# A change to a kernel

A Trainium2 kernel in raw Bass. Each change is traced through the code before it is run; then its result is given, and at the end why.

## The inputs

From the reference program:

~~~python
kernel_name = 'mk_cond_seq_d2_seqx_r4_5d115a'
~~~

The reference program's inputs, by name, type and shape:

~~~text
x: float32 [8, 256, 256]
cond_1024: float32 [8, 256]
fside_BxSx3_0: float32 [8, 256, 3]
L0_cond_norm1_w: float32 [256]
L0_cond_qkv_w: float32 [768, 256]
L0_cond_q_norm_w: float32 [16]
L0_cond_k_norm_w: float32 [16]
L0_cond_proj_w: float32 [256, 256]
L0_cond_proj_b: float32 [256]
L0_cond_norm2_w: float32 [256]
L0_cond_w1: float32 [682, 256]
L0_cond_w3: float32 [682, 256]
L0_cond_w2: float32 [256, 682]
L0_cond_ada_w: float32 [1536, 256]
L0_cond_ada_b: float32 [1536]
L1_cond_W_mod: float32 [256, 1536]
L1_cond_b_mod: float32 [1536]
L1_cond_W_qkv: float32 [256, 3072]
L1_cond_W_out: float32 [1024, 256]
L1_cond_b_out: float32 [256]
L1_cond_W1: float32 [256, 1024]
L1_cond_b1: float32 [1024]
L1_cond_W2: float32 [1024, 256]
L1_cond_b2: float32 [256]
~~~

## The kernel

This version passes the check below. Parts that the changes do not touch are left out, as marked.

~~~python
from contextlib import ExitStack
import math
import numpy as np
import concourse.bass as bass
from concourse import mybir
F32 = mybir.dt.float32
F32R = mybir.dt.float32r
ALU = mybir.AluOpType
ACT = mybir.ActivationFunctionType
AX = mybir.AxisListType
P = 128
NB = 8
PASSES = 2 * NB
NTOK = 256
TT = NTOK // P
D = 256
FT = D // P
HEADS = 16
UNITS = HEADS // 2
# ... lines 20 to 24 left out
SCALE = [16 ** -0.5, 64 ** -0.5]
NMOD = 6 * D
BANKS = 6
RING = 12
class Count:
    def __init__(self, sem, *per):
        self.sem, self.per = sem, per if len(per) == 2 else per * 2
    def at(self, n, k):
        first = min(n, NB) * self.per[0] + max(n - NB, 0) * self.per[1]
        return max(first + k, 0)
def bcast(ap, axis, n):
    a = ap.unsqueeze(axis)
    shape = list(a.shape)
    shape[axis] = n
    return a.to_broadcast(shape)
def passes(n):
    return [n] if 0 <= n < PASSES else []
def first(n):
# ... lines 43 to 48 stand in the diff
    x_src = ins["x"].rearrange("b (t p) d -> b p t d", p=P)
    y_dst = out.rearrange("b (t p) d -> b p t d", p=P)
    gates = [nc.dram_tensor(f"gates{L}", [NB, 4 * D], F32, kind="Internal").ap() for L in range(2)]
    ctx = ExitStack()
    with ctx:
        def sb(name, shape, dt=F32):
            return ctx.enter_context(nc.sbuf_tensor(name, shape, dt))
# ... lines 56 to 59 left out
        def count(name, *per):
            return Count(sem(name), *per)
# ... lines 62 to 68 left out
        X = sb("X", [P, NB, TT, D])
        pt = sb("pt", [P, RING, 512])
        qk = sb("qk", [P, 8, 2, NTOK])
# ... lines 72 to 76 left out
        vf = area[:, :].rearrange("p (s t c) -> p s t c", s=2, t=TT)
        vz = sb("vz", [P, 2, TT, HEADS, 32])
        m2 = sb("m2", [P, 2, HEADS, 12])
        hact = sb("hact", [P, 8, NTOK])
        h = sb("h", [P, 2, FT, NTOK])
# ... lines 82 to 91 stand in the diff
        dg = sb("dg", [P, TT, D])
# ... lines 93 to 101 stand in the diff
        rinv = sb("rinv", [P, NTOK])
        hss = sb("hss", [P, TT, 32])
# ... lines 104 to 114 left out
        idsum = sb("idsum", [P, 32])
# ... lines 116 to 123 left out
        V, R = ps("V"), ps("R")
# ... lines 125 to 129 left out
        s_ident, s_zero, s_half, s_sums, s_sel, s_hot = (sem(x) for x in ("s_ident", "s_zero", "s_half", "s_sums", "s_sel", "s_hot"))
# ... lines 131 to 133 left out
        g1_in, g2_in = count("g1_in", 16), count("g2_in", 16)
        stored = sem("stored")
        st1, st2 = count("st1", 3, 2), count("st2", 3, 2)
        ms1, rs1, xn_ok, h_ok = count("ms1", 1), count("rs1", 1), count("xn_ok", 1), count("h_ok", 2)
# ... lines 138 to 149 stand in the diff
        turns, turn_of = [], {}
        def free_at(what, n, *i):
            if what == "mod":
                return mod_add, 4 * n + i[0] + 1
# ... lines 154 to 164 stand in the diff
                c, k = ((sw_ok, a_ok)[i[0] % 2], i[0] // 2 + 1) if n < NB else (a_ok, i[0] + 1)
            elif i:
                c, k = dict(qT=qka, nm=nm_ok, rb=ot_ok, qk=qraw_ok)[what], i[0] + 1
            else:
                c, k = dict(pj=(pjg_ok, 1), dn=(dng_ok, 1), xnT=(h_ok, 2), h2T=(h2_ok, 2))[what]
            return c.sem, c.at(n, k)
        def claim(pe, *name):
            i = len(turns)
            if i >= BANKS:
                free, value = free_at(*turns[i - BANKS])
                pe.wait_ge(free, value)
            turns.append(name)
            turn_of[name] = i
            return T[i % BANKS], t_full[i % BANKS]
        def filled(eng, *name):
            i = turn_of[name]
            eng.wait_ge(t_full[i % BANKS], i // BANKS + 1)
            return T[i % BANKS]
# ... lines 183 to 195 stand in the diff
            mm, tr = nc.tensor.matmul, nc.tensor.transpose
            def modulation(L):
                pe.wait_ge(c_act, L + 1)
                src = (cT, cact)[L]
                for q in range(4):
                    pe.wait_ge(mod_in[L][q // 2], 16)
                    bank, full = claim(pe, "mod", L, q)
                    for k in range(FT):
                        ins = mm(bank[0:NB, 0:384], src[:, k, :], wmod[L][:, k, 384 * q:384 * q + 384], start=(k == 0), stop=(k == FT - 1))
                    ins.then_inc(full, 1)
            def modulation_T(L):
                pe.wait_ge(mod_row, L + 1)
                bank, full = claim(pe, "modT", L)
                for j, c in enumerate([256, 384, 0, 128, 1024, 1152, 768, 896]):
                    ins = tr(bank[:, 8 * j:8 * j + 8], modr[:, c:c + P], ident[0:NB, 0:NB])
                ins.then_inc(full, 1)
            def turned(name, n, src, ok):
                pe.wait_ge(ok.sem, ok.at(n, 1))
                bank, full = claim(pe, name, n)
# ... lines 215 to 218 left out
                ins.then_inc(full, 1)
            def q_and_k(n, t):
                pe.wait_ge(wqkv_in[0], 16)
                pe.wait_ge(h_ok.sem, h_ok.at(n, 2))
                bank, full = claim(pe, "qk", n, t)
                for k in range(FT):
                    ins = mm(bank[:, :], h[:, n % 2, k, t * P:(t + 1) * P], wqkv[0][:, k, 0:512], start=(k == 0), stop=(k == FT - 1))
                ins.then_inc(full, 1)
            def stack_T(n, i):
                pe.wait_ge(st_ok.sem, st_ok.at(n, 2))
                bank, full = claim(pe, "qT", n, i)
# ... lines 230 to 233 left out
                ins.then_inc(full, 1)
            def unit_qk(n, u):
                pe.wait_ge(wqkv_in[1], 16)
                pe.wait_ge(h_ok.sem, h_ok.at(n, 2))
                bank, full = claim(pe, "q1", n, u)
                for q in range(2):
                    c = q * 1024 + u * P
# ... lines 241 to 246 stand in the diff
                if n < NB:
                    for t in range(TT):
                        for k in range(FT):
                            ins = mm(bank[:, t * D:(t + 1) * D], h[:, n % 2, k, t * P:(t + 1) * P], wqkv[0][:, k, 512:768], start=(k == 0), stop=(k == FT - 1))
                else:
                    t, c = i % 2, 2048 + 512 * (i // 2)
# ... lines 253 to 268 stand in the diff
            def maxima_T(n, half):
                pe.wait_ge(max_ok.sem, max_ok.at(n, 8 * half + 8))
                bank, full = claim(pe, "nm", n, half)
# ... lines 272 to 288 stand in the diff
            def weigh_first(n, g):
                pe.wait_ge(v_ok.sem, v_ok.at(n, 2))
                pe.wait_ge(ex_ok.sem, ex_ok.at(n, 8 * g + 8))
                pe.wait_ge(o_ok.sem, o_ok.at(n, g))
                if g == 0:
                    pe.wait_ge(rc_ok.sem, rc_ok.at(n, 0))
                for hh in range(2):
                    for kt in range(TT):
                        for q in range(4):
                            hd = 8 * g + 2 * q + hh
                            mm(V[32 * q:32 * q + 32, 0:NTOK], vz[:, n % 2, kt, hd, :], prob(n, hd)[:, kt * NTOK:(kt + 1) * NTOK],
                               start=(hh + kt == 0), stop=(hh + kt == 2))
                for hh in range(2):
                    for kt in range(TT):
                        for q in range(4):
                            ins = mm(R[32 * q:32 * q + 32, 0:NTOK], oh0[:, 2 * g + hh, :], prob(n, 8 * g + 2 * q + hh)[:, kt * NTOK:(kt + 1) * NTOK],
                                     start=(g + hh + kt == 0), stop=(g + hh + kt == 3))
# ... lines 306 to 339 stand in the diff
                        ins = mm(bank[:, t * D:(t + 1) * D], osb[:, o_tile(n, k), t * P:(t + 1) * P], wo[L][:, k, :], start=(k == 0), stop=(k == KO[L] - 1))
                ins.then_inc(full, 1)
            def hidden(n, i):
                L = n // NB
                pe.wait_ge(ffn_in[L], 16 * (3 - L))
                pe.wait_ge(h2_ok.sem, h2_ok.at(n, 2))
                bank, full = claim(pe, "hid", n, i)
# ... lines 347 to 351 left out
                ins.then_inc(full, 1)
            def down(n):
                L = n // NB
                pe.wait_ge(a_ok.sem, a_ok.at(n, a_ok.per[L]))
                bank, full = claim(pe, "dn", n)
                for t in range(TT):
                    for k in range(HID[L]):
                        ins = mm(bank[:, t * D:(t + 1) * D], hact[:, k, t * P:(t + 1) * P], w2[L][:, k, :], start=(k == 0), stop=(k == HID[L] - 1))
                ins.then_inc(full, 1)
            pe.wait_ge(s_ident, 2)
# ... lines 362 to 401 stand in the diff
                    if u == 2:
# ... lines 403 to 419 stand in the diff
                            modulation_T(1)
                    if u == 4:
                        for m in first(n):
                            weigh_first(m, 0)
                        for m in first(f):
                            q_and_k(m, 0)
                            q_and_k(m, 1)
                    if u == 5:
# ... lines 428 to 434 stand in the diff
                            hidden(m, 1)
                        for m in second(b):
                            for i in range(4):
                                hidden(m, i)
                    if u == 7:
# ... lines 440 to 445 stand in the diff
            for L in range(2):
                sp.dma_start(bmod[L], ins[("ada_b", "b_mod")[L]].partition_broadcast(NB)).then_inc(const_in, 16)
# ... lines 448 to 450 left out
                if L == 0:
# ... lines 452 to 458 left out
                    sp.dma_start(X[:, 0, :, :], x_src[0]).then_inc(x_in[0], 16)
                    sp.dma_start(wqkv[0][:, :, :], ins["qkvT0"].rearrange("p (k n) -> p k n", k=FT)).then_inc(wqkv_in[0], 16)
                    sp.dma_start(X[:, 1, :, :], x_src[1]).then_inc(x_in[1], 16)
# ... lines 462 to 466 left out
            for s in range(2, NB):
                sp.dma_start(X[:, s, :, :], x_src[s]).then_inc(x_in[s], 16)
# ... lines 469 to 477 left out
            for n in range(1, PASSES + 2):
                for m in passes(n - 1):
                    sp.wait_ge(dng_ok.sem, dng_ok.at(m, 0))
                    sp.wait_ge(x2b_ok.sem, x2b_ok.at(m, 0))
                    L = m // NB
# ... lines 483 to 486 left out
                for m in second(n - 2):
                    sp.wait_ge(y_ok.sem, y_ok.at(m, 1))
                    sp.dma_start(y_dst[m - NB], X[:, m - NB, :, :]).then_inc(stored, 16)
# ... lines 490 to 495 left out
        def _(pool):
            g = nc.gpsimd
            g.memset(ident[:, :], 0.0).then_inc(s_ident, 1)
# ... lines 499 to 504 left out
            g.memset(vz[:, :, :, :, :], 0.0).then_inc(s_zero, 1)
# ... lines 506 to 512 left out
            def gated_bias(n):
# ... lines 514 to 518 left out
                g.tensor_tensor(X[:, n % NB, :, :], X[:, n % NB, :, :], bcast(g1[:, 0, :], 1, TT), ALU.add).then_inc(xr_ok.sem, 1)
            def add_projected(n):
                pool.wait_ge(xr_ok.sem, xr_ok.at(n, 1))
                pool.wait_ge(pjg_ok.sem, pjg_ok.at(n, 1))
                g.tensor_tensor(X[:, n % NB, :, :], X[:, n % NB, :, :], pg[:, :, :], ALU.add).then_inc(x2_ok.sem, 1)
            def gated_bias2(n):
# ... lines 525 to 527 left out
                g.tensor_tensor(X[:, n % NB, :, :], X[:, n % NB, :, :], bcast(g2[:, 1, :], 1, TT), ALU.add).then_inc(x2b_ok.sem, 1)
            def add_down(n):
# ... lines 530 to 535 left out
                g.tensor_tensor(X[:, n % NB, :, :], X[:, n % NB, :, :], dg[:, :, :], ALU.add).then_inc(y_ok.sem, 1)
            def cos_part(n, t):
# ... lines 538 to 542 left out
                g.tensor_tensor(o4, i4, bcast(cs[:, TT * n + t, 0, :, :], 2, HEADS), ALU.mult).then_inc(m1_ok.sem, 1)
            def head_norm(n, t):
# ... lines 545 to 563 stand in the diff
                    if u == 2:
                        for m in passes(d):
                            add_down(m)
                    if u == 4:
                        for m in passes(b):
# ... lines 569 to 581 left out
        def _(act):
            a = nc.scalar
            act.wait_ge(trig_red, 1)
# ... lines 585 to 597 stand in the diff
                for ft in range(FT):
                    a.activation(dst[:, ft, :], bank[:, ft * NTOK:(ft + 1) * NTOK], ACT.Identity,
                                 bias=ab[:, n // NB, j + 2 + ft, n % NB:n % NB + 1], scale=ab[:, n // NB, j + ft, n % NB:n % NB + 1]).then_inc(ok.sem, 1)
            def raw_heads(n, t):
                bank = filled(act, "qk", n, t)
                act.wait_ge(hss_ok.sem, hss_ok.at(n, t))
                act.wait_ge(a_ok.sem, a_ok.at(n - 4, 2))
                a.activation(sq[:, :], bank[:, :], ACT.Square, scale=0.25).then_inc(sq_ok.sem, 1)
                act.wait_ge(qf_ok.sem, qf_ok.at(n - 1, t + 1))
                a.copy(qraw[:, t, :], bank[:, :]).then_inc(qraw_ok.sem, 1)
            def heads_T(n, i):
                bank = filled(act, "qT", n, i)
# ... lines 610 to 616 stand in the diff
                    act.wait_ge(s_zero, 3)
                    for hh in range(2):
                        for t in range(TT):
                            ins = a.copy(vz[:, n % 2, t, :, :].rearrange("p (u h) c -> p u h c", h=2)[:, :, hh, 16 * hh:16 * hh + 16],
                                         bank[:, t * D:(t + 1) * D].rearrange("p (u h c) -> p u h c", h=2, c=16)[:, :, hh, :])
                        ins.then_inc(v_ok.sem, 1)
                else:
                    a.copy(vf[:, n % 2, i % 2, 512 * (i // 2):512 * (i // 2) + 512], bank[:, :]).then_inc(v_ok.sem, 1)
            def keep_maxima(n, half):
                bank = filled(act, "nm", n, half)
                a.copy(nmT[:, half, :], bank[:, 0:NTOK]).then_inc(nm_ok.sem, 1)
            def exps(n, u):
                if (n, u) == (0, 0):
# ... lines 630 to 643 stand in the diff
                for j in range(2):
                    ins = a.activation(hact[:, 2 * i + j, :], bank[:, j * NTOK:(j + 1) * NTOK], ACT.Gelu, bias=b1c[:, 2 * i + j:2 * i + j + 1])
                ins.then_inc(a_ok.sem, 1)
# ... lines 647 to 669 stand in the diff
                    if u == 1:
                        for m in first(e):
                            heads_T(m, 0)
                            heads_T(m, 1)
                    if u == 2:
# ... lines 675 to 689 stand in the diff
                            keep_weighed(m, 0)
                        for m in first(f):
                            raw_heads(m, 0)
                            raw_heads(m, 1)
                    if u == 5:
# ... lines 695 to 701 stand in the diff
                    if u == 7:
                        for m in first(b):
# ... lines 704 to 706 left out
        def _(dve):
# ... lines 708 to 721 left out
            sa, ca, kt = ang[:, 1, :, :], ang[:, 0, :, :], kk[:, 0, :, :]
            step(v.tensor_scalar(kt, sa, 1 / (2 * math.pi), magic, ALU.mult, ALU.add))
            step(v.tensor_scalar(kt, kt, magic, None, ALU.subtract))
            for c in (c1, c2, c3):
                step(v.scalar_tensor_tensor(out=sa, in0=kt, scalar=-c, in1=sa, op0=ALU.mult, op1=ALU.add))
            pi = 3.1415925
            step(v.tensor_scalar(sa, sa, pi, -pi, ALU.min, ALU.max))
            step(v.tensor_scalar(ca, sa, math.pi / 2, None, ALU.add))
            step(v.tensor_scalar(kt, ca, pi, -2 * math.pi, ALU.is_gt, ALU.mult))
# ... lines 731 to 747 stand in the diff
            v.tensor_scalar(cact[:, :, :], cact[:, :, :], 0.5, None, ALU.mult).then_inc(c_act, 2)
            def tables():
                dve.wait_ge(trig_sin, 1)
                step(v.tensor_scalar(kk[:, 1, :, :], trig[:, 1, :, :], -1.0, None, ALU.mult))
# ... lines 752 to 759 left out
            def modulation(L):
                for q in range(4):
                    bank = filled(dve, "mod", L, q)
                    v.tensor_tensor(modr[:, 384 * q:384 * q + 384], bank[0:NB, 0:384], bmod[L][:, 384 * q:384 * q + 384], ALU.add).then_inc(mod_add, 1)
# ... lines 764 to 770 left out
            def modulation_T(L):
                bank = filled(dve, "modT", L)
                for j in range(8):
                    src, to = bank[:, 8 * j:8 * j + 8], ab[:, L, j, :]
# ... lines 775 to 782 left out
            def norm_stats(n, src, st, ag, ms, st_ok_, ms_ok):
                L = n // NB
# ... lines 785 to 793 left out
                if L == 0:
                    v.tensor_tensor(ms, ag[:, :, 0], ag[:, :, 0], ALU.mult).then_inc(st_ok_.sem, 1)
                    dve.wait_ge(st_ok_.sem, st_ok_.at(n, 3))
                    v.scalar_tensor_tensor(out=ms, in0=ms, scalar=EPS[0], in1=ag[:, :, 1], op0=ALU.add, op1=ALU.add).then_inc(ms_ok.sem, 1)
                else:
                    v.tensor_scalar(ms, ag[:, :, 1], EPS[1], None, ALU.add).then_inc(ms_ok.sem, 1)
# ... lines 800 to 816 left out
            def norm2_stats(n):
                dve.wait_ge(x2_ok.sem, x2_ok.at(n, 1))
                norm_stats(n, X[:, n % NB, :, :], stat2, aggr2, msq2[:, :], st2, ms2)
            def norm2(n):
                dve.wait_ge(rs2.sem, rs2.at(n, 1))
                dve.wait_ge(h2_ok.sem, h2_ok.at(n, 0))
                normed(n, xn2, X[:, n % NB, :, :], aggr2, rstd2, xn2_ok)
            def maxima(n, u):
# ... lines 825 to 838 stand in the diff
                v.tensor_reduce(hss[:, t, :], sq[:, :].rearrange("p (h d) -> p h d", d=16), AX.X, ALU.add).then_inc(hss_ok.sem, 1)
            def sin_part(n, t):
# ... lines 841 to 848 left out
            def rotate(n, t):
# ... lines 850 to 852 left out
                v.tensor_tensor(f3, f3, m2[:, :, :, :].rearrange("p q h d -> p (q h) d"), ALU.add).then_inc(qf_ok.sem, 1)
            def scale_heads(n, t):
                dve.wait_ge(qf_ok.sem, qf_ok.at(n, t + 1))
                dve.wait_ge(hr_ok.sem, hr_ok.at(n, t + 1))
                dve.wait_ge(qka.sem, qka.at(n, 0))
# ... lines 858 to 864 stand in the diff
                dve.wait_ge(o_ok.sem, o_ok.at(n, 2 * j + 2))
                to = osb[:, o_tile(n, 2 * j):o_tile(n, 2 * j) + 2, :].rearrange("p a b -> p (a b)")
                v.tensor_tensor(to, to, bank[:, :], ALU.mult).then_inc(ot_ok.sem, 1)
            def gate_projected(n):
                bank = filled(dve, "pj", n)
                dve.wait_ge(x2_ok.sem, x2_ok.at(n, 0))
                dve.wait_ge(g1_in.sem, g1_in.at(n, 16))
                v.tensor_tensor(pg[:, :, :], bank[:, :].rearrange("p (t d) -> p t d", t=TT), bcast(g1[:, 1, :], 1, TT), ALU.mult).then_inc(pjg_ok.sem, 1)
            def gate_down(n):
                bank = filled(dve, "dn", n)
                dve.wait_ge(y_ok.sem, y_ok.at(n, 0))
                dve.wait_ge(g2_in.sem, g2_in.at(n, 16))
                v.tensor_tensor(dg[:, :, :], bank[:, :].rearrange("p (t d) -> p t d", t=TT), bcast(g2[:, 0, :], 1, TT), ALU.mult).then_inc(dng_ok.sem, 1)
# ... lines 878 to 884 stand in the diff
                v.scalar_tensor_tensor(out=hact[:, 2 * p:2 * p + 2, :].rearrange("p a b -> p (a b)"), in0=bank[:, :], scalar=0.5, in1=t1[:, p % 2, :],
                                       op0=ALU.mult, op1=ALU.mult).then_inc(a_ok.sem, 1)
            dve.wait_ge(s_half, 1)
            dve.wait_ge(const_in, 16 * 8)
            modulation(0)
# ... lines 890 to 926 stand in the diff
                    if u == 3:
                        for m in passes(b):
# ... lines 929 to 987 left out
    arrays, ins = {}, {}
# ... lines 989 to 991 left out
        ins[name] = nc.dram_tensor(f"in_{name}", a.shape, _mybir.dt.from_np(a.dtype), kind="ExternalInput").ap()
# ... lines 993 to 996 left out
~~~

## The check

Each version is built for the chip and then run in the instruction-level simulator with its race detector on. The run must end, and the outputs must be finite and agree with the reference within bounds. A version can fail by a data race, a semaphore race, a deadlock, NaN or inf, wrong values, a read of memory that it has not written, or a refusal by the build. The simulator fills memory that was never written with NaN and refuses most reads of bytes that still belong to an earlier tile. The race detector takes semaphore waits and drains, with what follows from them, as order. Queue order serves between TensorE's matmuls and transposes, except in the row-tile case below; on another engine it does not order a compute instruction's write after an earlier compute instruction's read, whatever the distance. It also counts as data races, when nothing orders them, two engines on one PSUM bank and 32-partition quadrant, reads included; two matmuls from different row tiles of one tiling mode into one bank and quadrant; and two Pool instructions in which different Q7 cores both read or both write the same 16 partitions, the cores being counted from each operand's start partition. A wait on an engine's compute instruction covers its earlier compute instructions. Most reads of SBUF or PSUM bytes last written under another tensor's name are refused, padding included.

## Change 1, to the kernel above

~~~diff
--- before.py
+++ after.py
@@ -43,6 +43,8 @@
     return [n] if 0 <= n < NB else []
 def second(n):
     return [n] if NB <= n < PASSES else []
+def coming(n):
+    return first(n + 2) + second(n + 1)
 def unit_at(n, v):
     return [(m, v % UNITS) for m in passes(n + v // UNITS)]
 def build(nc, ins, out):
@@ -82,10 +84,10 @@
         h2 = sb("h2", [P, FT, NTOK])
         xn = sb("xn", [P, TT, D])
         xn2 = sb("xn2", [P, TT, D])
-        th = sb("th", [P, 2, 512])
+        th = sb("th", [P, 512])
+        qk1 = sb("qk1", [P, 2, 2, 2, NTOK], F32R)
         t1 = sb("t1", [P, 2, 512])
         sq = t1[:, 1, :]
-        pair = vz[:, 0, :, :, :].rearrange("p t h c -> p (t h c)").rearrange("p (s c) -> p s c", s=4)
         g1 = sb("g1", [P, 2, D])
         g2 = sb("g2", [P, 2, D])
         pg = sb("pg", [P, TT, D])
@@ -93,9 +95,9 @@
         cs = sb("cs", [P, NB * TT, 2, 2, 16])
         ident = sb("ident", [P, P])
         sel0 = sb("sel0", [P, 4, P], F32R)
-        sel1 = sb("sel1", [P, UNITS, P], F32R)
         oh0 = sb("oh0", [P, 4, 32])
-        oh1 = sb("oh1", [P, UNITS, 64])
+        negm, negb = sb("negm", [P, 2, TT]), sb("negb", [P, 2, 2, TT])
+        rsum, rinv1 = sb("rsum", [P, 2, 2, TT]), sb("rinv1", [P, 2, 2, TT])
         rb0 = sb("rb0", [P, 2, P])
         nm = sb("nm", [P, 2, TT, P])
         nmT = sb("nmT", [P, 2, NTOK], F32R)
@@ -138,12 +140,13 @@
         ms2, rs2, xn2_ok, h2_ok = count("ms2", 1), count("rs2", 1), count("xn2_ok", 1), count("h2_ok", 2)
         sq_ok, qraw_ok, hss_ok, hr_ok = count("sq_ok", 2, 0), count("qraw_ok", 2, 0), count("hss_ok", 2, 0), count("hr_ok", 2, 0)
         m1_ok, m2_ok, qf_ok, st_ok = count("m1_ok", 2, 0), count("m2_ok", 2, 0), count("qf_ok", 2, 0), count("st_ok", 2, 0)
-        qka, qkd = count("qka", 4), count("qkd", 0, 4)
+        qka, qkd = count("qka", 4, 8), count("qkd", 0, 8)
         v_ok = count("v_ok", 2, 4)
-        max_ok, nm_ok, ex_ok = count("max_ok", 16), count("nm_ok", 2), count("ex_ok", 16)
-        pair_ok = count("pair_ok", 0, 16)
+        max_ok, nm_ok, ex_ok = count("max_ok", 16, 8), count("nm_ok", 2, 0), count("ex_ok", 16)
+        bias_ok, rd_ok, pn_ok = count("bias_ok", 0, 8), count("rd_ok", 0, 8), count("pn_ok", 0, 16)
+        pta_ok, ptd_ok = count("pta_ok", 0, 8), count("ptd_ok", 0, 8)
         av_full, o_ok = count("av_full", 2, 8), count("o_ok", 2, 8)
-        rc_ok, ot_ok = count("rc_ok", 1), count("ot_ok", 1, 4)
+        rc_ok, ot_ok = count("rc_ok", 1, 0), count("ot_ok", 1, 0)
         xr_ok, pjg_ok, x2_ok, x2b_ok = count("xr_ok", 1), count("pjg_ok", 1), count("x2_ok", 1), count("x2b_ok", 0, 1)
         tanh_ok, sw_ok, a_ok = count("tanh_ok", 3, 0), count("sw_ok", 3, 0), count("a_ok", 3, 4)
         dng_ok, y_ok = count("dng_ok", 1), count("y_ok", 1)
@@ -154,11 +157,13 @@
             if what == "modT":
                 return mod_ab, n + 1
             if what == "s1":
-                c, k = max_ok, 2 * i[0] + i[1] + 1
+                c, k = (max_ok if n < NB else ex_ok), 2 * i[0] + i[1] + 1
+            elif what == "pT":
+                c, k = (pta_ok, ptd_ok)[i[1]], i[0] + 1
             elif what == "s2":
                 c, k = ex_ok, 2 * i[0] + i[1] + 1
             elif what == "q1":
-                c, k = (qkd if i[0] % 2 else qka), i[0] // 2 + 1
+                c, k = qkd, i[0] + 1
             elif what == "v":
                 c, k = v_ok, 2 if n < NB else i[0] + 1
             elif what == "hid":
@@ -183,13 +188,17 @@
         def bank_of(*name):
             return T[turn_of[name] % BANKS]
         def tile_of(n, hd):
-            if n < NB:
-                return slice(32 * (hd % 4), 32 * (hd % 4) + 32), 4 * (n % 2) + hd // 4
-            return slice(64 * (hd % 2), 64 * (hd % 2) + 64), hd // 2
+            return slice(32 * (hd % 4), 32 * (hd % 4) + 32), 4 * (n % 2) + hd // 4
+        def unit_tiles(u):
+            return qk1[:, u % 2, 0, :, :], qk1[:, u % 2, 1, :, :]
         def o_tile(n, i):
             return 8 + 2 * (n % 2) + i if n < NB else (UNITS * (n - NB) + i) % RING
         def prob(n, hd):
             return pt[:, (HEADS * n + hd) % RING, :]
+        def weight(hd):
+            return pt[:, (8 + hd % 6) % RING, :]
+        def weight_T(hd):
+            return pt[:, 2 + hd % 4, :]
         block = ctx.enter_context(nc.Block())
         @block.tensor
         def _(pe):
@@ -241,6 +250,27 @@
                     for k in range(FT):
                         ins = mm(bank[:, q * NTOK:(q + 1) * NTOK], wqkv[1][:, k, c:c + P], h[:, n % 2, k, :], start=(k == 0), stop=(k == FT - 1))
                 ins.then_inc(full, 1)
+            def unit_scores(n, u):
+                pe.wait_ge(qka.sem, qka.at(n, u + 1))
+                pe.wait_ge(qkd.sem, qkd.at(n, u + 1))
+                banks = [claim(pe, "s1", n, u, hh) for hh in range(2)]
+                high, low = unit_tiles(u)
+                for t in range(TT):
+                    for j, (x, y) in enumerate([(high, high), (low, high), (high, low)]):
+                        for hh in range(2):
+                            r = slice(64 * hh, 64 * hh + 64)
+                            ins = mm(banks[hh][0][:, t * NTOK:(t + 1) * NTOK], x[r, 0, t * P:(t + 1) * P], y[r, 1, :], start=(j == 0), stop=(j == 2))
+                            if t == TT - 1 and j == 2:
+                                ins.then_inc(banks[hh][1], 1)
+            def turn_weights(n, u):
+                for hh in range(2):
+                    pe.wait_ge(pn_ok.sem, pn_ok.at(n, 2 * u + hh + 1))
+                    bank, full = claim(pe, "pT", n, u, hh)
+                    src = weight(2 * u + hh)
+                    for kt in range(TT):
+                        for t in range(TT):
+                            ins = tr(bank[:, kt * NTOK + t * P:kt * NTOK + (t + 1) * P], src[:, t * NTOK + kt * P:t * NTOK + (kt + 1) * P], ident[:, :])
+                    ins.then_inc(full, 1)
             def values(n, i):
                 pe.wait_ge(h_ok.sem, h_ok.at(n, 2))
                 bank, full = claim(pe, "v", n, i)
@@ -253,16 +283,12 @@
                     for k in range(FT):
                         ins = mm(bank[:, :], h[:, n % 2, k, t * P:(t + 1) * P], wqkv[1][:, k, c:c + 512], start=(k == 0), stop=(k == FT - 1))
                 ins.then_inc(full, 1)
-            def scores(n, u, units):
-                if n < NB:
-                    pe.wait_ge(qka.sem, qka.at(n, u // 2 + 1))
-                else:
-                    c = qkd if u % 2 else qka
-                    pe.wait_ge(c.sem, c.at(n, u // 2 + 1))
-                banks = [claim(pe, "s1", n, u + i // 2, i % 2) for i in range(2 * units)]
+            def scores(n, j):
+                pe.wait_ge(qka.sem, qka.at(n, j + 1))
+                banks = [claim(pe, "s1", n, 2 * j + i // 2, i % 2) for i in range(4)]
                 for t in range(TT):
                     for i, (bank, full) in enumerate(banks):
-                        r, tile = tile_of(n, 2 * u + i)
+                        r, tile = tile_of(n, 4 * j + i)
                         ins = mm(bank[:, t * NTOK:(t + 1) * NTOK], qk[r, tile, 0, t * P:(t + 1) * P], qk[r, tile, 1, :], start=True, stop=True)
                         if t == TT - 1:
                             ins.then_inc(full, 1)
@@ -272,17 +298,16 @@
                 for t in range(TT):
                     ins = tr(bank[:, t * P:(t + 1) * P], nm[:, half, t, :], ident[:, :])
                 ins.then_inc(full, 1)
-            def scores_T(n, u, units):
-                half = u // 4
+            def scores_T(n, j):
+                half = j // 2
                 pe.wait_ge(nm_ok.sem, nm_ok.at(n, half + 1))
-                banks = [claim(pe, "s2", n, u + i // 2, i % 2) for i in range(2 * units)]
+                banks = [claim(pe, "s2", n, 2 * j + i // 2, i % 2) for i in range(4)]
                 for i, (bank, _) in enumerate(banks):
-                    r, _ = tile_of(n, 2 * u + i)
-                    sel = sel0[r, (2 * u + i) // 4, :] if n < NB else sel1[r, u, :]
-                    mm(bank[:, :], sel, bcast(nmT[r, half, :], 1, 2), start=True, stop=False)
+                    r, _ = tile_of(n, 4 * j + i)
+                    mm(bank[:, :], sel0[r, j, :], bcast(nmT[r, half, :], 1, 2), start=True, stop=False)
                 for kt in range(TT):
                     for i, (bank, full) in enumerate(banks):
-                        r, tile = tile_of(n, 2 * u + i)
+                        r, tile = tile_of(n, 4 * j + i)
                         ins = mm(bank[:, kt * NTOK:(kt + 1) * NTOK], qk[r, tile, 1, kt * P:(kt + 1) * P], qk[r, tile, 0, :], start=False, stop=(kt == TT - 1))
                         if kt == TT - 1:
                             ins.then_inc(full, 1)
@@ -306,34 +331,28 @@
                 ins.then_inc(av_full.sem, 1)
             def weigh_second(n, u):
                 pe.wait_ge(v_ok.sem, v_ok.at(n, 2 if u < 4 else 4))
-                pe.wait_ge(ex_ok.sem, ex_ok.at(n, 2 * u + 2))
+                pe.wait_ge(pta_ok.sem, pta_ok.at(n, u + 1))
+                pe.wait_ge(ptd_ok.sem, ptd_ok.at(n, u + 1))
                 pe.wait_ge(o_ok.sem, o_ok.at(n, u))
-                if u == 0:
-                    pe.wait_ge(rc_ok.sem, rc_ok.at(n, 0))
                 for kt in range(TT):
                     for hh in range(2):
                         hd = 2 * u + hh
-                        mm(V[64 * hh:64 * hh + 64, 0:NTOK], vf[:, n % 2, kt, 64 * hd:64 * hd + 64], prob(n, hd)[:, kt * NTOK:(kt + 1) * NTOK],
-                           start=(kt == 0), stop=(kt == TT - 1))
-                pe.wait_ge(pair_ok.sem, pair_ok.at(n, 2 * u + 2))
-                for hh in range(2):
-                    ins = mm(R[64 * hh:64 * hh + 64, 0:NTOK], oh1[:, u, :], pair[:, (2 * u + hh) % 4, :], start=(u == 0), stop=(u == UNITS - 1))
+                        ins = mm(V[64 * hh:64 * hh + 64, 0:NTOK], vf[:, n % 2, kt, 64 * hd:64 * hd + 64], weight_T(hd)[:, kt * NTOK:(kt + 1) * NTOK],
+                                 start=(kt == 0), stop=(kt == TT - 1))
                 ins.then_inc(av_full.sem, 1)
             def spread(n, j):
                 pe.wait_ge(rc_ok.sem, rc_ok.at(n, 1))
                 bank, full = claim(pe, "rb", n, j)
                 for i in range(2):
-                    if n < NB:
-                        ins = mm(bank[:, i * NTOK:(i + 1) * NTOK], rb0[:, i, :], rinv[:, :], start=True, stop=True)
-                    else:
-                        for hh in range(2):
-                            r = slice(64 * hh, 64 * hh + 64)
-                            ins = mm(bank[r, i * NTOK:(i + 1) * NTOK], sel1[r, 2 * j + i, 0:64].bitcast(F32), rinv[r, :], start=True, stop=True)
+                    ins = mm(bank[:, i * NTOK:(i + 1) * NTOK], rb0[:, i, :], rinv[:, :], start=True, stop=True)
                 ins.then_inc(full, 1)
             def project(n):
                 L = n // NB
                 pe.wait_ge(wo_in[L], 16)
-                pe.wait_ge(ot_ok.sem, ot_ok.at(n, ot_ok.per[L]))
+                if L == 0:
+                    pe.wait_ge(ot_ok.sem, ot_ok.at(n, 1))
+                else:
+                    pe.wait_ge(o_ok.sem, o_ok.at(n, UNITS))
                 bank, full = claim(pe, "pj", n)
                 for t in range(TT):
                     for k in range(KO[L]):
@@ -362,40 +381,37 @@
             modulation(0)
             modulation_T(0)
             pe.wait_ge(s_zero, 2)
-            pe.wait_ge(s_sel, 3)
+            pe.wait_ge(s_sel, 2)
             pe.wait_ge(s_hot, 2)
             for n in range(-2, PASSES + 2):
                 b, d, e, f = n - 1, n - 2, n + 1, n + 2
                 for u in range(UNITS):
+                    if u == 0:
+                        for m in first(b):
+                            weigh_first(m, 1)
+                    for m, v in unit_at(n, u + 2):
+                        for m in second(m):
+                            unit_scores(m, v)
                     for m in second(n):
-                        scores_T(m, u, 1)
+                        turn_weights(m, u)
                     for m in first(n):
                         if u % 2 == 0:
-                            scores_T(m, u, 2)
-                    for m, v in unit_at(n, u + 6):
-                        for m in second(m):
-                            scores(m, v, 1)
+                            scores_T(m, u // 2)
                     for m, v in unit_at(n, u + 5):
                         for m in first(m):
                             if u % 2:
-                                scores(m, v, 2)
-                    for m, v in unit_at(n, u + 7):
+                                scores(m, v // 2)
+                    for m, v in unit_at(n, u + 3):
                         for m in second(m):
                             unit_qk(m, v)
-                    for m, v in unit_at(n, u - 1):
-                        for m in second(m):
-                            weigh_second(m, v)
                     if u == 0:
-                        for m in first(b):
-                            weigh_first(m, 1)
                         for m in first(d):
                             down(m)
                     if u == 1:
                         for m in second(d):
                             down(m)
-                        for m in passes(b):
-                            for j in range(ot_ok.per[m // NB]):
-                                spread(m, j)
+                        for m in first(b):
+                            spread(m, 0)
                         for m in first(e):
                             stack_T(m, 0)
                             stack_T(m, 1)
@@ -403,17 +419,17 @@
                         for m in first(e):
                             stack_T(m, 2)
                             stack_T(m, 3)
-                        for m in passes(n):
+                        for m in first(n):
                             maxima_T(m, 1)
                         for m in first(e):
                             values(m, 0)
                         for m in passes(b):
                             project(m)
-                    if 2 <= u <= 5:
+                    if u >= 4:
                         for m in second(e):
-                            values(m, u - 2)
+                            values(m, u - 4)
                     if u == 3:
-                        for m in passes(f):
+                        for m in coming(n):
                             turned("xnT", m, xn, xn_ok)
                         if n == -1:
                             modulation(1)
@@ -428,7 +444,7 @@
                         for m in passes(b):
                             turned("h2T", m, xn2, xn2_ok)
                     if u == 6:
-                        for m in passes(e):
+                        for m in first(e):
                             maxima_T(m, 0)
                         for m in first(b):
                             hidden(m, 0)
@@ -440,6 +456,9 @@
                         for m in first(b):
                             for i in range(2, 6):
                                 hidden(m, i)
+                    for m, v in unit_at(n, u - 1):
+                        for m in second(m):
+                            weigh_second(m, v)
         @block.sync
         def _(sp):
             sp.dma_start(cT[:, :, :], ins["cT"].rearrange("p (k b) -> p k b", k=FT)).then_inc(const_in, 16)
@@ -545,19 +564,11 @@
                 pool.wait_ge(hss_ok.sem, hss_ok.at(n, t + 1))
                 pool.wait_ge(st_ok.sem, st_ok.at(n - 1, t + 1))
                 g.tensor_tensor(hr[:, t, :], hss[:, t, :], mhalf[:, :], ALU.pow).then_inc(hr_ok.sem, 1)
-            def pair_up(n, u):
-                for hh in range(2):
-                    pool.wait_ge(ex_ok.sem, ex_ok.at(n, 2 * u + hh + 1))
-                    pool.wait_ge(av_full.sem, av_full.at(n, u - 1))
-                    p = prob(n, 2 * u + hh)
-                    g.tensor_tensor(pair[:, (2 * u + hh) % 4, :], p[:, 0:NTOK], p[:, NTOK:2 * NTOK], ALU.add).then_inc(pair_ok.sem, 1)
             for n in range(-2, PASSES + 2):
                 b, d, f = n - 1, n - 2, n + 2
                 for u in range(UNITS):
-                    for m in second(n):
-                        pair_up(m, u)
                     if u == 1:
-                        for m in passes(f):
+                        for m in coming(n):
                             spread1(m)
                         for m in passes(b):
                             gated_bias(m)
@@ -585,13 +596,12 @@
             a.activation(trig[:, :, :, :], ang[:, :, :, :], ACT.Sin).then_inc(trig_sin, 1)
             act.wait_ge(const_in, 16 * 8)
             a.activation(cact[:, :, :], cT[:, :, :], ACT.Tanh, scale=0.5).then_inc(c_tanh, 1)
-            act.wait_ge(s_sums, 3)
+            act.wait_ge(s_sums, 2)
             for q in range(4):
                 ins = a.copy(rb0[:, :, 32 * q:32 * q + 32].rearrange("p g (h d) -> p g h d", d=16),
                              bcast(ident[:, 32 * q:32 * q + 4].rearrange("p (g h) -> p g h", g=2), 3, 16))
             ins.then_inc(s_sel, 1)
             a.copy(sel0[:, :, :], bcast(idsum[:, 8:12], 2, P)).then_inc(s_sel, 1)
-            a.copy(sel1[:, :, :], bcast(idsum[:, 0:8], 2, P)).then_inc(s_sel, 1)
             def modulated(n, name, dst, ok, j):
                 bank = filled(act, name, n)
                 act.wait_ge(mod_ab, n // NB + 1)
@@ -610,7 +620,7 @@
                 a.copy(qk[:, 4 * (n % 2) + i, :, :].rearrange("p q c -> p (q c)"), bank[:, :]).then_inc(qka.sem, 1)
             def unit_heads(n, u):
                 bank = filled(act, "q1", n, u)
-                a.copy(qk[:, u, :, :].rearrange("p q c -> p (q c)"), bank[:, :]).then_inc(qka.sem, 1)
+                a.copy(unit_tiles(u)[0].rearrange("p q c -> p (q c)"), bank[:, :]).then_inc(qka.sem, 1)
             def keep_values(n, i):
                 bank = filled(act, "v", n, i)
                 if n < NB:
@@ -630,14 +640,30 @@
                     act.wait_ge(mod_ab, 2)
                 for hh in range(2):
                     bank = filled(act, "s2", n, u, hh)
-                    a.activation(prob(n, 2 * u + hh), bank[:, :], ACT.Exp, scale=SCALE[n // NB]).then_inc(ex_ok.sem, 1)
+                    a.activation(prob(n, 2 * u + hh), bank[:, :], ACT.Exp, scale=SCALE[0]).then_inc(ex_ok.sem, 1)
+            def unit_exps(n, u):
+                act.wait_ge(bias_ok.sem, bias_ok.at(n, u + 1))
+                if n == NB and u == 2:
+                    act.wait_ge(av_full.sem, av_full.at(NB - 1, 2))
+                for hh in range(2):
+                    bank = filled(act, "s1", n, u, hh)
+                    for t in range(TT):
+                        c = slice(t * NTOK, (t + 1) * NTOK)
+                        ins = a.activation(weight(2 * u + hh)[:, c], bank[:, c], ACT.Exp, bias=negb[:, u % 2, hh, t:t + 1], scale=SCALE[1],
+                                           accum_out=rsum[:, u % 2, hh, t:t + 1])
+                    ins.then_inc(ex_ok.sem, 1)
+            def keep_turned(n, u):
+                bank = filled(act, "pT", n, u, 0)
+                if n == NB and u < 2:
+                    act.wait_ge(av_full.sem, av_full.at(NB - 1, 2))
+                a.copy(weight_T(2 * u), bank[:, :]).then_inc(pta_ok.sem, 1)
             def keep_weighed(n, i):
                 act.wait_ge(av_full.sem, av_full.at(n, i + 1))
                 a.copy(osb[:, o_tile(n, i), :], V[:, 0:NTOK]).then_inc(o_ok.sem, 1)
             def gate(n, p):
                 bank = filled(act, "hid", n, 2 * p)
-                act.wait_ge(sw_ok.sem, sw_ok.at(n, p - 1))
-                a.activation(th[:, p % 2, :], bank[:, :], ACT.Tanh, scale=0.5).then_inc(tanh_ok.sem, 1)
+                act.wait_ge(sw_ok.sem, sw_ok.at(n, p))
+                a.activation(th[:, :], bank[:, :], ACT.Tanh, scale=0.5).then_inc(tanh_ok.sem, 1)
             def gelu(n, i):
                 act.wait_ge(b1_in, 16)
                 bank = filled(act, "hid", n, i)
@@ -647,23 +673,25 @@
             for n in range(-2, PASSES + 2):
                 b, d, e, f = n - 1, n - 2, n + 1, n + 2
                 for u in range(UNITS):
+                    if u == 7:
+                        for m in second(b):
+                            for i in range(4):
+                                gelu(m, i)
+                    for m, v in unit_at(n, u - 2):
+                        for m in second(m):
+                            keep_weighed(m, v)
                     for m in second(n):
-                        exps(m, u)
+                        keep_turned(m, u)
+                    for m, v in unit_at(n, u + 2):
+                        for m in second(m):
+                            unit_exps(m, v)
+                    for m, v in unit_at(n, u + 3):
+                        for m in second(m):
+                            unit_heads(m, v)
                     for m in first(n):
                         if u % 2 == 0:
                             exps(m, u)
                             exps(m, u + 1)
-                    if u == 7:
-                        for m in second(b):
-                            for i in range(4):
-                                gelu(m, i)
-                    for m, v in unit_at(n, u + 7):
-                        for m in second(m):
-                            if v % 2 == 0:
-                                unit_heads(m, v)
-                    for m, v in unit_at(n, u - 1):
-                        for m in second(m):
-                            keep_weighed(m, v)
                     if u == 0:
                         for m in first(b):
                             keep_weighed(m, 1)
@@ -675,15 +703,15 @@
                         for m in first(e):
                             heads_T(m, 2)
                             heads_T(m, 3)
-                        for m in passes(n):
+                        for m in first(n):
                             keep_maxima(m, 1)
                         for m in first(e):
                             keep_values(m, 0)
-                    if 2 <= u <= 5:
+                    if u >= 4:
                         for m in second(e):
-                            keep_values(m, u - 2)
+                            keep_values(m, u - 4)
                     if u == 3:
-                        for m in passes(f):
+                        for m in coming(n):
                             modulated(m, "xnT", h[:, m % 2, :, :], h_ok, 0)
                     if u == 4:
                         for m in first(n):
@@ -695,7 +723,7 @@
                         for m in passes(b):
                             modulated(m, "h2T", h2, h2_ok, 4)
                     if u == 6:
-                        for m in passes(e):
+                        for m in first(e):
                             keep_maxima(m, 0)
                         for m in first(b):
                             gate(m, 0)
@@ -731,17 +759,13 @@
             step(v.tensor_tensor(ca, ca, kt, ALU.add))
             v.tensor_scalar(ca, ca, pi, -pi, ALU.min, ALU.max).then_inc(trig_red, 1)
             dve.wait_ge(s_ident, 2)
-            v.tensor_tensor(idsum[:, 0:8], ident[:, 0:8], ident[:, 64:72], ALU.add).then_inc(s_sums, 1)
             v.tensor_tensor(idsum[:, 12:16], ident[:, 0:4], ident[:, 32:36], ALU.add).then_inc(s_sums, 1)
             v.tensor_tensor(idsum[:, 16:20], ident[:, 64:68], ident[:, 96:100], ALU.add)
-            v.memset(oh0[:, :, :], 0.0)
-            v.memset(oh1[:, :, :], 0.0).then_inc(s_hot, 1)
+            v.memset(oh0[:, :, :], 0.0).then_inc(s_hot, 1)
             dve.wait_ge(s_hot, 1)
             v.tensor_tensor(idsum[:, 8:12], idsum[:, 12:16], idsum[:, 16:20], ALU.add).then_inc(s_sums, 1)
             for i in range(4):
-                v.memset(oh0[:, i, :].rearrange("p (a c) -> p a c", c=4)[:, :, i], 1.0)
-            for i in range(UNITS):
-                ins = v.memset(oh1[:, i, :].rearrange("p (a c) -> p a c", c=8)[:, :, i], 1.0)
+                ins = v.memset(oh0[:, i, :].rearrange("p (a c) -> p a c", c=4)[:, :, i], 1.0)
             ins.then_inc(s_hot, 1)
             dve.wait_ge(c_tanh, 1)
             step(v.scalar_tensor_tensor(out=cact[:, :, :], in0=cact[:, :, :], scalar=1.0, in1=cT[:, :, :], op0=ALU.add, op1=ALU.mult))
@@ -825,14 +849,38 @@
                 dve.wait_ge(s_zero, 1)
                 for hh in range(2):
                     hd = 2 * u + hh
-                    col = 32 * (hd % 4) + hd // 4 if n < NB else 64 * hh + u
+                    col = 32 * (hd % 4) + hd // 4
                     bank = filled(dve, "s1", n, u, hh)
                     if u % 4 == 0 and hh == 0:
                         dve.wait_ge(nm_ok.sem, nm_ok.at(n - 1, u // 4 + 1))
                     v.tensor_reduce(nm[:, u // 4, :, col], bank[:, :].rearrange("p (t k) -> p t k", t=TT), AX.X, ALU.max, negate=True).then_inc(max_ok.sem, 1)
+            def unit_maxima(n, u):
+                dve.wait_ge(bias_ok.sem, bias_ok.at(n, u))
+                for hh in range(2):
+                    bank = filled(dve, "s1", n, u, hh)
+                    ins = v.tensor_reduce(negm[:, hh, :], bank[:, :].rearrange("p (t k) -> p t k", t=TT), AX.X, ALU.max, negate=True)
+                ins.then_inc(max_ok.sem, 1)
+                dve.wait_ge(max_ok.sem, max_ok.at(n, u + 1))
+                v.tensor_scalar(negb[:, u % 2, :, :], negm[:, :, :], SCALE[1], None, ALU.mult).then_inc(bias_ok.sem, 1)
+            def normalise_weights(n, u):
+                dve.wait_ge(ex_ok.sem, ex_ok.at(n, 2 * u + 2))
+                v.reciprocal(rinv1[:, u % 2, :, :], rsum[:, u % 2, :, :]).then_inc(rd_ok.sem, 1)
+                dve.wait_ge(rd_ok.sem, rd_ok.at(n, u + 1))
+                for hh in range(2):
+                    for t in range(TT):
+                        x = weight(2 * u + hh)[:, t * NTOK:(t + 1) * NTOK]
+                        ins = v.tensor_scalar(x, x, rinv1[:, u % 2, hh, t:t + 1], None, ALU.mult)
+                    ins.then_inc(pn_ok.sem, 1)
+            def keep_turned(n, u):
+                bank = filled(dve, "pT", n, u, 1)
+                if n == NB and u < 2:
+                    dve.wait_ge(av_full.sem, av_full.at(NB - 1, 2))
+                v.tensor_copy(weight_T(2 * u + 1), bank[:, :]).then_inc(ptd_ok.sem, 1)
             def unit_heads(n, u):
-                bank = filled(dve, "q1", n, u)
-                v.tensor_copy(qk[:, u, :, :].rearrange("p q c -> p (q c)"), bank[:, :]).then_inc(qkd.sem, 1)
+                high, low = unit_tiles(u)
+                dve.wait_ge(qka.sem, qka.at(n, u + 1))
+                v.tensor_tensor(low.rearrange("p q c -> p (q c)"), bank_of("q1", n, u)[:, :],
+                                high.bitcast(F32).rearrange("p q c -> p (q c)"), ALU.subtract).then_inc(qkd.sem, 1)
             def head_sums(n, t):
                 dve.wait_ge(sq_ok.sem, sq_ok.at(n, t + 1))
                 dve.wait_ge(hr_ok.sem, hr_ok.at(n - 1, t + 1))
@@ -858,7 +906,7 @@
                 v.tensor_tensor(stack[:, t, :, :, 0:16].rearrange("p q h c -> p (q h) c"), m1[:, t, :].rearrange("p (h d) -> p h d", d=16),
                                 bcast(hr[:, t, :], 2, 16), ALU.mult).then_inc(st_ok.sem, 1)
             def invert(n):
-                dve.wait_ge(av_full.sem, av_full.at(n, av_full.per[n // NB]))
+                dve.wait_ge(av_full.sem, av_full.at(n, 2))
                 v.reciprocal(rinv[:, :], R[:, 0:NTOK]).then_inc(rc_ok.sem, 1)
             def normalise(n, j):
                 bank = filled(dve, "rb", n, j)
@@ -878,7 +926,7 @@
             def swiglu(n, p):
                 dve.wait_ge(tanh_ok.sem, tanh_ok.at(n, p + 1))
                 dve.wait_ge(gates_out[1], 16)
-                v.scalar_tensor_tensor(out=t1[:, p % 2, :], in0=th[:, p % 2, :], scalar=1.0, in1=bank_of("hid", n, 2 * p)[:, :],
+                v.scalar_tensor_tensor(out=t1[:, p % 2, :], in0=th[:, :], scalar=1.0, in1=bank_of("hid", n, 2 * p)[:, :],
                                        op0=ALU.add, op1=ALU.mult).then_inc(sw_ok.sem, 1)
                 bank = filled(dve, "hid", n, 2 * p + 1)
                 dve.wait_ge(sw_ok.sem, sw_ok.at(n, p + 1))
@@ -890,37 +938,40 @@
             for n in range(-2, PASSES + 2):
                 b, d, e, f = n - 1, n - 2, n + 1, n + 2
                 for u in range(UNITS):
-                    for m, w in unit_at(n, u + 6):
+                    for m, w in unit_at(n, u + 1):
                         for m in second(m):
-                            maxima(m, w)
+                            normalise_weights(m, w)
+                    for m, w in unit_at(n, u + 2):
+                        for m in second(m):
+                            unit_maxima(m, w)
+                    for m in second(n):
+                        keep_turned(m, u)
+                    for m, w in unit_at(n, u + 3):
+                        for m in second(m):
+                            unit_heads(m, w)
                     for m, w in unit_at(n, u + 5):
                         for m in first(m):
                             if u % 2:
                                 maxima(m, w)
                                 maxima(m, w + 1)
-                    for m, w in unit_at(n, u + 7):
-                        for m in second(m):
-                            if w % 2:
-                                unit_heads(m, w)
                     if u == 0:
                         for m in first(e):
                             scale_heads(m, 1)
-                        for m in passes(f):
+                        for m in coming(n):
                             norm1_stats(m)
                         if n == -2:
                             modulation_T(0)
-                        for m in passes(b):
+                        for m in first(b):
                             invert(m)
                         for m in first(d):
                             gate_down(m)
                     if u == 1:
                         for m in second(d):
                             gate_down(m)
-                        for m in passes(b):
-                            for j in range(ot_ok.per[m // NB]):
-                                normalise(m, j)
+                        for m in first(b):
+                            normalise(m, 0)
                     if u == 2:
-                        for m in passes(f):
+                        for m in coming(n):
                             norm1(m)
                         if n == -2:
                             tables()
~~~

### Trace

1. Diff, in order.
 - Helpers: `coming(n)` gives passes n+2 of the first half and n+1 of the second.
 - Buffers: `th` loses a slot; `sel1`, `oh1` and `pair` go; `qk1` (F32R), `negm`, `negb`, `rsum` and `rinv1` come.
 - Counts: `qka` 4/8, `qkd` 0/8, `max_ok` 16/8, `nm_ok`, `rc_ok` and `ot_ok` 0 in the second half; `pair_ok` replaced by `bias_ok`, `rd_ok`, `pn_ok`, `pta_ok`, `ptd_ok`. `ex_ok` stays 16.
 - `free_at`: second-half "s1" freed by `ex_ok`, "pT" by `pta_ok`/`ptd_ok`, "q1" by `qkd`.
 - Tiles: `weight` in `pt` slots 8-11, 0, 1; `weight_T` in slots 2-5.
 - PE: `unit_scores`, `turn_weights`, new `weigh_second`, reordered slots.
 - Pool: `pair_up` goes.
 - ACT: `unit_exps`, `keep_turned`, `gate` wait, reordered slots.
 - DVE: `unit_maxima`, `normalise_weights`, `keep_turned`, `unit_heads`, setup trimmed.

2. Space. Removed per partition: `sel1` 8·128·4 = 4096, `oh1` 8·64·4 = 2048, half of `th` 2048, together 8192 B. Added: `qk1` 2·2·2·256·4 = 8192, small tiles 16+32+32+32 = 112 B. The growth is about a hundred bytes; the total cannot be formed from the printed lines.

3. Setup. `s_sums` now gets two increments, with the last on `idsum[:, 8:12]`, and ACT waits for 2. `s_sel` gets two, and PE waits for 2. `s_hot` gets 1 from the memset and 1 from the last ones-column, and PE waits for 2. These agree.

4. Does the single `th` get overwritten early? `gate(n, p)` waits `sw_ok.at(n, p)`, reached when the first `swiglu` op of p-1 has read `th`. For p = 0 the value is the whole of the earlier pass. Closed.

5. `low` in DVE `unit_heads` reads the q1 bank by `bank_of`, without `filled`. Its wait `qka.at(n, u + 1)` follows ACT's copy, which waited for `t_full`, so the bank is full and ACT has left it. The bank frees on `qkd`, after both readers. Closed. `unit_scores` writes two row tiles (partitions 0-63, 64-127) into two different banks, which is what the Trainium skill's PSUM page asks of row tiles. Within one bank, group t = 0 ends before t = 1 starts. Closed.

6. `negb[v%2]`: DVE writes unit v after `normalise_weights(v-1)` waited `ex_ok.at(n, 2v)`, so on a steady pass the exps of v-2 have read it. `rinv1` of unit w: DVE's `max_ok` wait inside an intervening `unit_maxima` covers the earlier `tensor_scalar` reads. Closed.

7. `weight_T` slots recur every two units. ACT's `keep_weighed(u-2)` waits for `weigh_second(u-2)` before `keep_turned(u)`; DVE's wait on pT(u,1) covers PE's earlier `weigh_second(u-2)`. At the boundary, n = 8 and u < 2 wait `av_full.at(7, 2)`. Closed. `weight` slots recur every three units; `keep_turned(u)` before `unit_exps(u+2)` shows that PE turned unit u-1. Closed.

8. The boundary between passes 7 and 8. `ex_ok` is one semaphore for `exps` and `unit_exps`; values assume all of pass 7's sixteen come before pass 8's. At n = 7, `unit_at(n, u + 2)` with u = 6 gives (8, 0). ACT's order in that slot is `unit_exps(8,0)`, then `unit_heads(8,1)` (u+3 = 9), then `exps(7,6)` and `exps(7,7)`. So can the count be misread? Before the slot the value is 7·16 + 12 = 124. `unit_exps(8,0)` takes it to 126. Pass 7's last four would take it to 130.

9. What waits on it? PE in the same slot, n = 7, u = 6:
 - `unit_scores(8,0)`: claims s1(8,0,0), s1(8,0,1).
 - `turn_weights`: none, as `second(7)` is empty.
 - `scores_T(7, 3)`: claims s2(7,6,0), s2(7,6,1), s2(7,7,0), s2(7,7,1).
 - `scores`: u is even, and `first(8)` is empty; no claim.
 - `unit_qk(8,1)`: claims q1(8,1).
 The q1 claim is the seventh in a row, and BANKS = 6, so `turns[i - BANKS]` is s1(8,0,0). `free_at` returns `ex_ok` with k = 2·0+0+1, and `at(8, 1)` = 8·16 + 1 = 129.

10. Can 129 be reached? The count stands at 126 after `unit_exps(8,0)`. The next increments on `ex_ok` are from `exps(7,6)` (127, 128) and `exps(7,7)` (129, 130). On ACT these stand behind `unit_heads(8,1)`, whose `filled(act, "q1", n, u)` waits for the full semaphore of q1(8,1). That is incremented by the last matmul of `unit_qk(8,1)`, which PE issues only after its claim's wait for 129. No other printed line increments `ex_ok`. PE waits for ACT's later exps, and ACT waits for PE's q1 bank: a cycle, on every schedule, since each engine waits in its own program order.

11. Could the run escape by the `unit_heads` work being elsewhere? DVE's `unit_heads(8,1)` waits `qka.at(8, 2)`, itself behind ACT's copy, so it adds no progress. The `s2` matmuls have been issued, so data for `exps(7,6)` is ready, but ACT is stopped ahead of them.

12. Does something earlier fail? `unit_qk(8,0)` at u = 5 and its copy need only `h_ok` for pass 8, made at u = 3 through `coming(7) = [8]`, and weights. `qka.at(8, 1)` = 33 comes after pass 7's four at n = 6. `maxima(7,6)` and `maxima(7,7)` are done at n = 7, u = 1, before `unit_maxima(8,0)` at u = 6, so `max_ok` keeps its order. `unit_exps(8,0)` writes slots 8 and 9, which held heads 4 and 5 of pass 7; `weigh_first(7,0)` read them at u = 4, and ACT's `keep_weighed(7,0)` waited for that. No earlier fault appears.

13. Weighing. The out-of-order `ex_ok` count also lets waits such as s2(7,6,0)'s 125 be met too soon, but the run would stop before such a reuse is claimed. The cycle in step 10 is certain and stands first: the forecast is that the run stops at n = 7, u = 6, with PE waiting for `ex_ok` 129 and ACT waiting for q1(8,1).

Verdict before the run: it deadlocks (chance of passing: 4 in 100).

### Result

The version deadlocked.

~~~text
DeadlockException: Deadlock detected!
simulate(): machine quiescent with 29 timeline(s) still parked — deadlock:
  core 0 I-2524: parked on SemWait { wait: SyncWait { sync_type: semaphore, id: 170, ant_name: Some("ex_ok"), wait_mode: sem_ge_imm, wait_value: Some(129), wait_reg: None }, receive_overhead_ns: 29 }
  core 0 I-6228: parked on SemWait { wait: SyncWait { sync_type: semaphore, id: 187, ant_name: Some("dng_ok"), wait_mode: sem_ge_imm, wait_value: Some(7), wait_reg: None }, receive_overhead_ns: 0 }
  core 0 I-6520: parked on SemWait { wait: SyncWait { sync_type: semaphore, id: 149, ant_name: Some("ms1"), wait_mode: sem_ge_imm, wait_value: Some(10), wait_reg: None }, receive_overhead_ns: 35 }
  core 0 I-7332: parked on SemWait { wait: SyncWait { sync_type: semaphore, id: 101, ant_name: Some("t_full1"), wait_mode: sem_ge_imm, wait_value: Some(70), wait_reg: None }, receive_overhead_ns: 8 }
[cut]
~~~

## Trying a fix

Step 10 found this: I-2524 is PE's parked `ex_ok` wait for 129. ACT must run pass 7's last `exps` before `unit_exps(8,0)` and `unit_heads(8,1)`. Separately, `unit_exps(9,0)` reuses slot 9 without waiting for `turn_weights(8,6)` on head 13; units 0 and 1 need that wait.

~~~diff
--- before.py
+++ after.py
@@ -644,4 +644,6 @@
             def unit_exps(n, u):
                 act.wait_ge(bias_ok.sem, bias_ok.at(n, u + 1))
+                if n > NB and u < 2:
+                    filled(act, "pT", n - 1, u + 6, 1)
                 if n == NB and u == 2:
                     act.wait_ge(av_full.sem, av_full.at(NB - 1, 2))
@@ -683,4 +685,8 @@
                     for m in second(n):
                         keep_turned(m, u)
+                    for m in first(n):
+                        if u % 2 == 0:
+                            exps(m, u)
+                            exps(m, u + 1)
                     for m, v in unit_at(n, u + 2):
                         for m in second(m):
@@ -689,8 +695,4 @@
                         for m in second(m):
                             unit_heads(m, v)
-                    for m in first(n):
-                        if u % 2 == 0:
-                            exps(m, u)
-                            exps(m, u + 1)
                     if u == 0:
                         for m in first(b):
~~~

Pass 7's four increments now bring `ex_ok` to 128 before `unit_exps(8,0)` makes 129 and 130; the banks that its `s2` claims need are freed in slots 4 and 5, so the cycle is gone. The added wait asks for PE's second transpose bank of the same slot, whose claim needs nothing later from ACT. No space or count changes. The main risk is a hidden fault in left-out lines, or another ordering in the second half that the deadlock concealed. Chance of passing: 76 in 100.

The patched version passed the check.

The run confirms that the cycle is gone; the version was not run on a chip. The reorder of `exps` cures the deadlock at the cost of `unit_exps(8,0)` now standing behind pass 7's last `exps`. The added `pT` wait was not tested alone, so the code, not the run, speaks for it. It also holds back the first head's write, where only the second needs it; a rotation over passes in `weight` would avoid that.

## Why change 1 failed

The rule comes from the code: `at` turns a pass and a step into one cumulative count, so every engine that shares a semaphore between passes must finish one pass's increments before the next pass's. Each engine also waits in program order, so an increment behind a blocked wait cannot release anyone. Before the change each pass's `exps` ran in its own slots, which kept that order. A chip would hang too.

The trace in hindsight. The forecast was right, and steps 8 to 10 decided it. Step 7 is false in "`weight` slots recur every three units": 16 heads is not a multiple of 6, so across second passes unit 6 (heads 12, 13) and the next pass's unit 0 share slots 8 and 9, two units apart; unit 7 and the next pass's unit 1 share slots 10 and 11. There "shows that PE turned unit u-1" does not help: ACT's `keep_turned(n,6)` waits only for head 12's transposes, so `unit_exps(n+1,0)` may overwrite slot 9 while PE still reads head 13. No run reached that data race. The patched version orders it with the wait for the second `pT` bank. Step 13's early 125 is true arithmetic, and the reorder of `exps` removes it.

To carry over. When a change moves one pass's work ahead of the previous pass's on an engine, check every semaphore that both increment against its cumulative count. Where a ring index starts again at a pass boundary, recount the distance to the last use of each slot, and see that a wait covers the shortest one.
